# Moving the first feed-forward gate/up matmuls and the final layer norms into the last attention batch, with the closing head-merge steps respaced across all engines

A Trainium2 kernel in raw Bass, reviewed for correctness before it was run.

## The reference

~~~python
import numpy as np
import jax
import jax.numpy as jnp
def _softmax(x, axis=-1):
    return jax.nn.softmax(x, axis=axis)
def _gelu(x):
    return jax.nn.gelu(x, approximate=True)
def _silu(x):
    return jax.nn.silu(x)
def _sigmoid(x):
    return jax.nn.sigmoid(x)
def _layernorm(x, axis=-1, eps=1e-05):
    m = jnp.mean(x, axis=axis, keepdims=True)
    v = jnp.var(x, axis=axis, keepdims=True)
    return (x - m) / jnp.sqrt(v + eps)
def _scatter_add(tgt, idx, src, axis=0):
    return tgt.at[idx].add(src)
def _segment_sum(src, seg, n):
    return jax.ops.segment_sum(src, seg, n)
kernel_name = 'mk_flamingo_gated_d2_seqx_r8_3cb2fe'
def setup_inputs(seed: int=0):
    np.random.seed(seed)
    _w = jnp.asarray
    def _rec_inputs():
        import jax
        import jax.numpy as jnp
        _rk = jax.random.key(seed)
        x = 7.22e-05 + 1 * jax.random.normal(jax.random.fold_in(_rk, 1), (4, 256, 256), jnp.float32)
        _lenS = 256 - jax.random.randint(jax.random.fold_in(_rk, 7), (4,), 0, max(1, 256 // 4) + 1, jnp.int32)
        _lenS2 = 256 - jax.random.randint(jax.random.fold_in(_rk, 8), (4,), 0, max(1, 256 // 4) + 1, jnp.int32)
        _ctx_2048P = jax.random.normal(jax.random.fold_in(_rk, 11), (4, 16, 256), jnp.float32)
        _ctx_2048c = jax.random.dirichlet(jax.random.fold_in(_rk, 511), 0.3 * jnp.ones((16,), jnp.float32), (4, 256))
        _ctx_2048t = jnp.einsum('bsk,bkd->bsd', _ctx_2048c, _ctx_2048P)
        _ctx_2048t = _ctx_2048t * jax.lax.rsqrt(jnp.mean(jnp.square(_ctx_2048t)) + 1e-12) * 0.953939
        ctx_2048 = 4.13588e-05 + 0.999923 * (_ctx_2048t + 0.3 * jax.random.normal(jax.random.fold_in(_rk, 611), (4, 256, 256), jnp.float32))
        _validS = jnp.arange(256)[None, :] < _lenS[:, None]
        _validS2 = jnp.arange(256)[None, :] < _lenS2[:, None]
        _causal = jnp.tril(jnp.ones((256, 256), dtype=bool))
        mask_BxS2_if1 = jnp.where(jnp.ones((4, 256), dtype=bool), 1, 0).astype(jnp.int32)
        _g = jax.random.normal(jax.random.fold_in(_rk, 9001), (2, 2), jnp.float32)
        _g = jnp.sign(_g) * jnp.maximum(jnp.abs(_g), 1.0) + (_g == 0) * 1.0
        g_xattn = _g[0]
        g_ffn = _g[1]
        return (x, ctx_2048, mask_BxS2_if1, g_xattn, g_ffn)
    x, ctx_2048, mask_BxS2_if1, g_xattn, g_ffn = _rec_inputs()
    def _L0_xattn_setup():
        import jax, jax.numpy as jnp
        import numpy as np
        B, S, DIM, HD = (4, 128, 256, 128)
        H = DIM // HD
        GN_EPS = 0.001
        def _decay_masks(n_heads, seq_len):
            gam = 1.0 - 2.0 ** (-5.0 - jnp.arange(n_heads, dtype=jnp.float32))
            idx = jnp.arange(seq_len, dtype=jnp.float32)
            expo = idx[None, :] - idx[:, None]
            D = jnp.where(expo[None, :, :] <= 0, gam[:, None, None] ** expo[None, :, :], 0.0)
            return D / jnp.sqrt(D.sum(axis=-1))[:, None, :]
        key = jax.random.key(seed)
        ks = jax.random.split(key, 8)
        x = jax.random.normal(ks[0], (B, S, DIM), dtype=jnp.float32)
        k = jax.random.normal(ks[1], (B, S, DIM), dtype=jnp.float32)
        v = jax.random.normal(ks[2], (B, S, DIM), dtype=jnp.float32)
        Wh = jax.random.normal(ks[3], (H, HD, HD), dtype=jnp.float32) / np.sqrt(HD)
        wg_w = jax.random.normal(ks[4], (DIM, DIM), dtype=jnp.float32) / np.sqrt(DIM)
        wo_w = jax.random.normal(ks[5], (DIM, DIM), dtype=jnp.float32) / np.sqrt(DIM)
        gn_gamma = jnp.ones((DIM,), dtype=jnp.float32)
        gn_beta = jnp.zeros((DIM,), dtype=jnp.float32)
        return {'x': x, 'k': k, 'v': v, 'Wh': Wh, 'wg_w': wg_w, 'wo_w': wo_w, 'gn_gamma': gn_gamma, 'gn_beta': gn_beta}
    _L0_xattn_all = _L0_xattn_setup()
    _L0_xattn_in = {k: v for k, v in _L0_xattn_all.items() if k in ('Wh', 'wg_w', 'wo_w', 'gn_gamma', 'gn_beta')}
    del _L0_xattn_all
    def _L0_ffn_setup():
        import jax, jax.numpy as jnp
        import numpy as np
        B, S, H, I, E = (2, 256, 256, 176, 8)
        TOP_K = 2
        key = jax.random.key(seed)
        k0, k1, k2, k3, k4 = jax.random.split(key, 5)
        scale = float(np.sqrt(2.0 / (H + I)))
        return {'hidden_states': jax.random.normal(k0, (B, S, H), dtype=jnp.float32), 'router_w': jax.random.normal(k1, (E, H), dtype=jnp.float32) * H ** (-0.5), 'gate_w': jax.random.normal(k2, (E, I, H), dtype=jnp.float32) * scale, 'up_w': jax.random.normal(k3, (E, I, H), dtype=jnp.float32) * scale, 'down_w': jax.random.normal(k4, (E, H, I), dtype=jnp.float32) * scale}
    _L0_ffn_all = _L0_ffn_setup()
    _L0_ffn_in = {k: v for k, v in _L0_ffn_all.items() if k in ('router_w', 'gate_w', 'up_w', 'down_w')}
    del _L0_ffn_all
    def _L1_xattn_setup():
        import jax, jax.numpy as jnp
        import numpy as np
        D_MODEL = 256
        N_HEADS = 32
        N_GROUPS = 8
        HEAD_DIM = D_MODEL // N_HEADS
        BATCH, SEQ = (2, 128)
        NEG_INF = float('-inf')
        key = jax.random.key(seed)
        ks = jax.random.split(key, 9)
        s = 0.02
        return {'Q': jax.random.normal(ks[0], (BATCH, SEQ, D_MODEL), jnp.float32), 'K': jax.random.normal(ks[1], (BATCH, SEQ, D_MODEL), jnp.float32), 'V': jax.random.normal(ks[2], (BATCH, SEQ, D_MODEL), jnp.float32), 'attention_mask': jnp.ones((BATCH, SEQ), jnp.int32), 'w_q': jax.random.normal(ks[3], (D_MODEL, D_MODEL), jnp.float32) * s, 'w_k': jax.random.normal(ks[4], (HEAD_DIM * N_GROUPS, D_MODEL), jnp.float32) * s, 'w_v': jax.random.normal(ks[5], (HEAD_DIM * N_GROUPS, D_MODEL), jnp.float32) * s, 'w_o': jax.random.normal(ks[6], (D_MODEL, D_MODEL), jnp.float32) * s, 'b_o': jnp.zeros((D_MODEL,), jnp.float32)}
    _L1_xattn_all = _L1_xattn_setup()
    _L1_xattn_in = {k: v for k, v in _L1_xattn_all.items() if k in ('w_q', 'w_k', 'w_v', 'w_o', 'b_o')}
    del _L1_xattn_all
    def _L1_ffn_setup():
        import jax, jax.numpy as jnp
        import numpy as np
        def _sparsify_2to4(h):
            B, S, I = h.shape
            g = h.reshape(B, S, I // 4, 4)
            a = jnp.abs(g)
            _, idx = jax.lax.top_k(a, 2)
            pos = jnp.arange(4)
            mask = (pos == idx[..., 0:1]) | (pos == idx[..., 1:2])
            return (g * mask.astype(g.dtype)).reshape(B, S, I)
        key = jax.random.key(seed)
        k1, k2, k3, k4 = jax.random.split(key, 4)
        B, S, H, I = (4, 256, 256, 1024)
        x = jax.random.normal(k1, (B, S, H), dtype=jnp.float32)
        w_gate = jax.random.normal(k2, (H, I), dtype=jnp.float32) / np.sqrt(H)
        w_up = jax.random.normal(k3, (H, I), dtype=jnp.float32) / np.sqrt(H)
        w_down = jax.random.normal(k4, (I, H), dtype=jnp.float32) / np.sqrt(I)
        return {'x': x, 'w_gate': w_gate, 'w_up': w_up, 'w_down': w_down}
    _L1_ffn_all = _L1_ffn_setup()
    _L1_ffn_in = {k: v for k, v in _L1_ffn_all.items() if k in ('w_gate', 'w_up', 'w_down')}
    del _L1_ffn_all
    return {'x': x, 'ctx_2048': ctx_2048, 'mask_BxS2_if1': mask_BxS2_if1, 'g_xattn': g_xattn, 'g_ffn': g_ffn, 'L0_xattn_Wh': _L0_xattn_in['Wh'], 'L0_xattn_wg_w': _L0_xattn_in['wg_w'], 'L0_xattn_wo_w': _L0_xattn_in['wo_w'], 'L0_xattn_gn_gamma': _L0_xattn_in['gn_gamma'], 'L0_xattn_gn_beta': _L0_xattn_in['gn_beta'], 'L0_ffn_router_w': _L0_ffn_in['router_w'], 'L0_ffn_gate_w': _L0_ffn_in['gate_w'], 'L0_ffn_up_w': _L0_ffn_in['up_w'], 'L0_ffn_down_w': _L0_ffn_in['down_w'], 'L1_xattn_w_q': _L1_xattn_in['w_q'], 'L1_xattn_w_k': _L1_xattn_in['w_k'], 'L1_xattn_w_v': _L1_xattn_in['w_v'], 'L1_xattn_w_o': _L1_xattn_in['w_o'], 'L1_xattn_b_o': _L1_xattn_in['b_o'], 'L1_ffn_w_gate': _L1_ffn_in['w_gate'], 'L1_ffn_w_up': _L1_ffn_in['w_up'], 'L1_ffn_w_down': _L1_ffn_in['w_down']}
def reference(x, ctx_2048, mask_BxS2_if1, g_xattn, g_ffn, L0_xattn_Wh, L0_xattn_wg_w, L0_xattn_wo_w, L0_xattn_gn_gamma, L0_xattn_gn_beta, L0_ffn_router_w, L0_ffn_gate_w, L0_ffn_up_w, L0_ffn_down_w, L1_xattn_w_q, L1_xattn_w_k, L1_xattn_w_v, L1_xattn_w_o, L1_xattn_b_o, L1_ffn_w_gate, L1_ffn_w_up, L1_ffn_w_down):
    import jax
    import jax.numpy as jnp
    def _L0_xattn_ref(x, k, v, Wh, wg_w, wo_w, gn_gamma, gn_beta):
        import jax, jax.numpy as jnp
        import numpy as np
        B, S, DIM, HD = (4, 128, 256, 128)
        H = DIM // HD
        GN_EPS = 0.001
        def _decay_masks(n_heads, seq_len):
            gam = 1.0 - 2.0 ** (-5.0 - jnp.arange(n_heads, dtype=jnp.float32))
            idx = jnp.arange(seq_len, dtype=jnp.float32)
            expo = idx[None, :] - idx[:, None]
            D = jnp.where(expo[None, :, :] <= 0, gam[:, None, None] ** expo[None, :, :], 0.0)
            return D / jnp.sqrt(D.sum(axis=-1))[:, None, :]
        b, s, dim = x.shape
        h, hd, _ = Wh.shape
        xh = x.reshape(b, s, h, hd)
        kh = k.reshape(b, s, h, hd)
        vh = v.reshape(b, s, h, hd)
        Q = jnp.einsum('bshd,hde->bshe', xh, Wh)
        K = jnp.einsum('bshd,hde->bshe', kh, Wh)
        V = jnp.einsum('bshd,hde->bshe', vh, Wh)
        scores = jnp.einsum('bshe,bthe->bhst', Q, K) / jnp.sqrt(jnp.float32(hd))
        Dn = _decay_masks(h, s)
        masked = scores * Dn[None, :, :, :]
        A = jnp.maximum(jnp.abs(masked.sum(axis=0)), 1.0)
        O = jnp.einsum('hst,bthe->bshe', A, V).reshape(b, s, dim)
        mu = O.mean(axis=-1, keepdims=True)
        var = O.var(axis=-1, keepdims=True)
        Y = (O - mu) / jnp.sqrt(var + GN_EPS) * gn_gamma + gn_beta
        W = jax.nn.relu(x @ wg_w)
        return W * Y @ wo_w
    def _L0_ffn_ref(hidden_states, router_w, gate_w, up_w, down_w):
        import jax, jax.numpy as jnp
        import numpy as np
        B, S, H, I, E = (2, 256, 256, 176, 8)
        TOP_K = 2
        b, s, h = hidden_states.shape
        e = router_w.shape[0]
        x = hidden_states.reshape(-1, h)
        logits = jnp.einsum('th,eh->te', x, router_w)
        top_vals, top_idx = jax.lax.top_k(logits, TOP_K)
        top_w = jax.nn.softmax(top_vals, axis=-1)
        expert = top_idx[:, 0]
        weight = top_w[:, 0]
        gate = jnp.einsum('th,eih->eti', x, gate_w)
        up = jnp.einsum('th,eih->eti', x, up_w)
        act = jax.nn.silu(gate) * up
        out_e = jnp.einsum('eti,ehi->eth', act, down_w)
        combine = jax.nn.one_hot(expert, e, dtype=x.dtype) * weight[:, None]
        out = jnp.einsum('eth,te->th', out_e, combine)
        return out.reshape(b, s, h)
    def _L1_xattn_ref(Q, K, V, attention_mask, w_q, w_k, w_v, w_o, b_o):
        import jax, jax.numpy as jnp
        import numpy as np
        D_MODEL = 256
        N_HEADS = 32
        N_GROUPS = 8
        HEAD_DIM = D_MODEL // N_HEADS
        BATCH, SEQ = (2, 128)
        NEG_INF = float('-inf')
        B, S, D = Q.shape
        G, HG, HD = (N_GROUPS, N_HEADS // N_GROUPS, HEAD_DIM)
        q = (Q @ w_q.T).reshape(B, S, G, HG, HD)
        k = (K @ w_k.T).reshape(B, S, G, HD)
        v = (V @ w_v.T).reshape(B, S, G, HD)
        scale = jnp.sqrt(jnp.float32(HD))
        scores = jnp.einsum('bnghd,bmgd->bnghm', q, k) / scale
        pad = (attention_mask == 0)[:, None, None, None, :]
        scores = jnp.where(pad, NEG_INF, scores)
        causal = jnp.tril(jnp.ones((S, S), bool))[None, :, None, None, :]
        scores = jnp.where(causal, scores, NEG_INF)
        attn = jax.nn.softmax(scores, axis=-1)
        out = jnp.einsum('bnghm,bmgd->bnghd', attn, v).reshape(B, S, D)
        return out @ w_o.T + b_o
    def _L1_ffn_ref(x, w_gate, w_up, w_down):
        import jax, jax.numpy as jnp
        import numpy as np
        def _sparsify_2to4(h):
            B, S, I = h.shape
            g = h.reshape(B, S, I // 4, 4)
            a = jnp.abs(g)
            _, idx = jax.lax.top_k(a, 2)
            pos = jnp.arange(4)
            mask = (pos == idx[..., 0:1]) | (pos == idx[..., 1:2])
            return (g * mask.astype(g.dtype)).reshape(B, S, I)
        h = jax.nn.silu(jnp.einsum('bsh,hi->bsi', x, w_gate)) * jnp.einsum('bsh,hi->bsi', x, w_up)
        h_sparse = _sparsify_2to4(h)
        return jnp.einsum('bsi,ih->bsh', h_sparse, w_down)
    x = x + jnp.tanh(g_xattn[0]) * _L0_xattn_ref(_layernorm(x, axis=-1), ctx_2048, ctx_2048, L0_xattn_Wh, L0_xattn_wg_w, L0_xattn_wo_w, L0_xattn_gn_gamma, L0_xattn_gn_beta)
    x = x + jnp.tanh(g_ffn[0]) * _L0_ffn_ref(_layernorm(x, axis=-1), L0_ffn_router_w, L0_ffn_gate_w, L0_ffn_up_w, L0_ffn_down_w)
    x = x + jnp.tanh(g_xattn[1]) * _L1_xattn_ref(_layernorm(x, axis=-1), ctx_2048, ctx_2048, mask_BxS2_if1, L1_xattn_w_q, L1_xattn_w_k, L1_xattn_w_v, L1_xattn_w_o, L1_xattn_b_o)
    x = x + jnp.tanh(g_ffn[1]) * _L1_ffn_ref(_layernorm(x, axis=-1), L1_ffn_w_gate, L1_ffn_w_up, L1_ffn_w_down)
    return x
_drawn_inputs = setup_inputs
def setup_inputs(seed=0):
    import zlib
    import numpy as np
    out = dict(_drawn_inputs(seed))
    spreads = {'g_ffn': (-1.0, 0.538),
     'L0_xattn_gn_gamma': (1.0, 0.2),
     'L0_xattn_gn_beta': (0.0, 0.1),
     'L1_xattn_b_o': (0.0, 0.1)}
    factors = {'L1_xattn_w_q': 8.0, 'L1_xattn_w_k': 8.0}
    for name, (base, spread) in spreads.items():
        noise = np.random.default_rng([zlib.crc32(name.encode()), seed]).standard_normal(out[name].shape)
        drawn = base * np.exp(spread * noise) if base else spread * noise
        out[name] = jnp.asarray(drawn.astype(out[name].dtype))
    for name, factor in factors.items():
        out[name] = (out[name] * factor).astype(out[name].dtype)
    return out
~~~

## The kernel before

This version passed the check below.

Parts that the change does not touch are left out, as marked.

~~~python
import numpy as np
import concourse.bass as bass
from concourse import mybir
from contextlib import ExitStack
P = 128
BATCH, SEQ, DIM = 4, 256, 256
TOKENS = BATCH * SEQ
TILES = TOKENS // P
KT = DIM // P
HALF_ORDER = tuple(range(0, TILES, 2)) + tuple(range(1, TILES, 2))
UNIT = 512
UNITS = TOKENS // UNIT
UNIT_TILES = UNIT // P
RET_HEADS, RET_HD = 2, 128
EXPERTS, EXPERT_I = 8, 176
SLOTS = TILES + EXPERTS - 1
SORTED_LOADS = (0, 2, 7)
EXPERT_R = EXPERT_I - P
HEADS, GROUPS, HD = 32, 8, 8
PER_GROUP = HEADS // GROUPS
QUADS = 4
HALVES = GROUPS // QUADS
FFN_I = 1024
FFN_MT = FFN_I // P
FFN_BLOCKS = FFN_I // 4 // P
LEAD = 12
QUERIES_AT = 10
NORM_STEPS, LATE_NORM_STEPS = (13, 15, 17, 19), (3, 4, 6, 7)
NEGATE_AT = 15
LN_EPS, GN_EPS = 1e-5, 1e-3
MASKED = -float(2.0 ** 100)
DEAD = -3.0e38
def build_program(nc, a, out):
    F32, F32R, BF16, I32 = mybir.dt.float32, mybir.dt.float32r, mybir.dt.bfloat16, mybir.dt.int32
    ALU = mybir.AluOpType
    ACT = mybir.ActivationFunctionType
    AX = mybir.AxisListType.X
    ctx = ExitStack()
    with ctx:
        def sb(name, shape, dt=F32):
            return ctx.enter_context(nc.sbuf_tensor(name, shape, dt))
        sems = {}
        def sem(name):
            if name not in sems:
                sems[name] = ctx.enter_context(nc.semaphore(name))
            return sems[name]
        x_sb = sb("x_sb", [P, TILES, DIM])
        ctxT = sb("ctxT", [P, KT, TOKENS])
        gamma = sb("gamma", [P, DIM])
        beta = sb("beta", [P, DIM])
        router = sb("router", [P, KT, EXPERTS])
        e_gu = sb("e_gu", [P, KT, EXPERTS, 2 * EXPERT_I])
# ... lines 53 to 58 left out
        f_flat = e_gu[:, :, :, :].rearrange("p t e n -> p (t e n)")
        f_gate = f_flat[:, 0:KT * FFN_I].rearrange("p (t n) -> p t n", t=KT)
        f_up = f_flat[:, KT * FFN_I:2 * KT * FFN_I].rearrange("p (t n) -> p t n", t=KT)
        f_down = e_down[:, :, :]
        gates = sb("gates", [P, 4])
# ... lines 64 to 80 left out
        xn = sb("xn", [P, 2, DIM])
        xT = sb("xT", [P, KT, TOKENS])
        logit = sb("logit", [P, TILES, EXPERTS])
        r_a = sb("r_a", [P, TILES, EXPERTS])
# ... lines 85 to 94 left out
        sact = sb("sact", [P, 2, EXPERT_I])
        silu = sb("silu", [P, 2, UNIT])
        prod = sb("prod", [P, 2, UNIT])
        vaug = sb("vaug", [P, TILES, GROUPS, 32])
        mx = sb("mx", [P, 2, 2, QUADS, HALVES, PER_GROUP])
# ... lines 100 to 126 left out
        with ExitStack() as early:
            def brief(name, shape):
                return early.enter_context(nc.sbuf_tensor(name, shape, F32))
# ... lines 130 to 136 left out
        avT = (prod, amat[:, :, :])
        cmps = ctxT[:, :, :].rearrange("p t n -> p (t n)").bitcast(BF16).rearrange("p (c n) -> p c n", n=UNIT)
        cmp1, cmp2, cmp3 = cmps[:, 0:3, :], cmps[:, 3:5, :], cmps[:, 5, :]
        wins = amat[:, :, :].rearrange("p h n -> p (h n)").bitcast(BF16).rearrange("p (c n) -> p c n", n=UNIT)
        x_sorted = nc.dram_tensor("x_sorted", (SLOTS * P, DIM), F32, kind="Internal").ap()
        y_sorted = nc.dram_tensor("y_sorted", (SLOTS * P, DIM), F32, kind="Internal").ap()
        banks = [ctx.enter_context(nc.psum_tensor(f"bank{i}", [P, UNIT], F32)) for i in range(8)]
        KINDS = {"main": (0, 1, 2, 3), "turn": (4, 5), "tok": (6, 7),
                 "max": (0, 1, 2), "exp": (3, 4, 5), "wide": (0, 1, 2, 3, 4, 5),
                 "turn1": (6,), "tok1": (7,), "last": (6, 7)}
        fills, occupant, turns = {}, {}, {}
        def acquire(pe, stage, i, kind):
            n = turns.get(kind, 0)
            turns[kind] = n + 1
# ... lines 151 to 156 left out
            return fills[stage, i]
        def filled(eng, stage, i):
            eng.wait_ge(sem(stage + "_ready"), i + 1)
            return fills[stage, i]
        def ready(ins, stage):
            ins.then_inc(sem(stage + "_ready"), 1)
        def taken(ins, stage):
            ins.then_inc(sem(stage + "_taken"), 1)
        def score_fill(n):
            q, c = divmod(n, 12)
# ... lines 167 to 172 left out
        def load(eng, name, dst, src):
            eng.dma_start(dst, src).then_inc(sem("in_" + name), 16)
        def loaded(eng, name, n=1):
            eng.wait_ge(sem("in_" + name), 16 * n)
        block = ctx.enter_context(nc.Block())
        @block.tensor
        def _(pe):
            def mm(dst, lhsT, rhs, first, last):
                return pe.matmul(dst, lhsT, rhs, start=first, stop=last)
            def ln_turn(layer, k, kind="turn"):
                dst = acquire(pe, f"ln{layer}", k, kind)
                pe.wait_ge(sem(f"xn{layer}"), k + 1)
# ... lines 185 to 187 left out
                ready(ins, f"ln{layer}")
            def turn_pair(stage, i, src, kind):
                dst = acquire(pe, stage, i, kind)
                for t in range(KT):
# ... lines 192 to 197 left out
            for i in range(4):
                h, u = divmod(i, UNITS)
                dst = acquire(pe, "rq", i, "main")
                pe.wait_ge(sem("ln0_taken"), UNIT_TILES * (u + 1))
                ready(mm(dst, wh[:, h, :], xT[:, h, u * UNIT:(u + 1) * UNIT], True, True), "rq")
            for i in range(4):
# ... lines 204 to 244 left out
            def logits(k):
                dst = acquire(pe, "log", 0, "main") if k == 0 else fills["log", 0]
                cols = slice(HALF_ORDER[k] * EXPERTS, (HALF_ORDER[k] + 1) * EXPERTS)
                pe.wait_ge(sem("ln1_taken"), k + 1)
                for t in range(KT):
                    ins = mm(dst[:, cols], xT[:, t, tile_cols(HALF_ORDER[k])], router[:, t, :], t == 0, t == KT - 1)
                if k == TILES - 1:
                    ready(ins, "log")
            gate(1)
            loaded(pe, "wo0")
            loaded(pe, "router")
            for k in range(TILES + 4):
                if k < TILES:
# ... lines 258 to 263 left out
                if 3 <= k < TILES + 3:
                    ln_turn(1, k - 3)
                if k >= 4:
                    logits(k - 4)
            pe.wait_ge(sem("onehot_made"), 1)
            loaded(pe, "tri")
            dst = acquire(pe, "rank", 0, "main")[:, 0:(TILES + 1) * EXPERTS].rearrange("p (k e) -> p k e", e=EXPERTS)
            pe.matmul(dst[:, 0:TILES, :], tri[:, 0, :], onehot16[:, :, :], start=True, stop=False, skip_group_check=True)
            for k in range(TILES):
                later = TILES - k
                ins = pe.matmul(dst[:, k + 1:TILES + 1, :], tri[:, 1, :],
                                onehot16[:, k, :].unsqueeze(1).to_broadcast([P, later, EXPERTS]),
                                start=False, stop=(k == TILES - 1), skip_group_check=True)
            ready(ins, "rank")
            def queries(b, n):
                if n in (QUERIES_AT, QUERIES_AT + 2):
                    ln_turn(2, 2 * b + (n - QUERIES_AT) // 2, "turn1")
                if n != QUERIES_AT + 4:
                    return
                seq = slice(b * SEQ, (b + 1) * SEQ)
                dst = acquire(pe, "qp", b, "tok1")
                pe.wait_ge(sem("ln2_taken"), 2 * b + 2)
                for q in range(HALVES):
                    for t in range(KT):
                        ins = mm(dst[:, q * SEQ:(q + 1) * SEQ], wq[:, t, tile_cols(q)], xT[:, t, seq], t == 0, t == KT - 1)
                ready(ins, "qp")
            def query_stack(b, one):
                s = b % 2
                pe.wait_ge(sem("qp_taken"), b + 1)
                for q in range(HALVES):
                    for h in range(2):
                        dst = acquire(pe, "qs", 4 * b + 2 * q + h, one)
                        for e in range(2):
                            hg = 2 * h + e
                            mm(dst[:, e * SEQ:(e + 1) * SEQ], selr[:, hg * P:(hg + 1) * P], qhi[:, s, q, :], True, False)
                            ins = mm(dst[:, e * SEQ:(e + 1) * SEQ], selr[:, (4 + hg) * P:(5 + hg) * P], qlo[:, s, q, :], False, True)
                        ready(ins, "qs")
            def keys(b, one):
                s = b % 2
                seq = slice(b * SEQ, (b + 1) * SEQ)
                dst = acquire(pe, "kp", b, one)
                if b == 0:
                    loaded(pe, "w1", 4)
                for t in range(KT):
                    ins = mm(dst[:, 0:SEQ], wk[:, t, :], ctxT[:, t, seq], t == 0, t == KT - 1)
                ready(ins, "kp")
                dst = acquire(pe, "vp", b, one)
                for r in range(2):
                    for t in range(KT):
                        w = GROUPS * HD
                        ins = mm(dst[:, r * w:(r + 1) * w], ctxT[:, t, tile_cols(2 * b + r)], wv[:, t, :], t == 0, t == KT - 1)
                ready(ins, "vp")
                if b == 0:
                    pe.wait_ge(sem("sel_made"), 2)
                    pe.wait_ge(sem("padrow_made"), 1)
                pe.wait_ge(sem("kp_taken"), b + 1)
                for q in range(HALVES):
                    dst = acquire(pe, f"ks{q}", b, one)
                    mm(dst[:, 0:SEQ], selr[:, (8 + q) * P:(9 + q) * P], khl[:, s, :], True, False)
                    ready(mm(dst[:, 0:SEQ], padselr[:, :], padrow[:, seq], False, True), f"ks{q}")
            def scores(b, n):
                s = b % 2
# ... lines 326 to 329 left out
                if n == 0:
                    if b == 0:
                        loaded(pe, "caus", 2)
                dst = acquire(pe, "sa", 24 * b + n, "max").rearrange("p (j m) -> p j m", m=(nt + 1) * P)
                pe.matmul(dst, qst[:, s, q, hg, tile_cols(nt)], kblk[s][q][:, quads, 0:(nt + 1) * P],
                          start=True, stop=False, skip_group_check=True)
                diagonal = dst[:, :, nt * P:(nt + 1) * P]
                ready(pe.matmul(diagonal, identb[:, :], causb[:, 0:diagonal.shape[1], :], start=False, stop=True,
                                skip_group_check=True), "sa")
            def neg_turn(b, kind):
                s = b % 2
                for nt in range(2):
                    dst = acquire(pe, "nmT", 2 * b + nt, kind)
                    pe.wait_ge(sem("nm_made"), 2 * b + nt + 1)
                    ready(pe.transpose(dst[0:2 * HEADS, 0:P], nmx[:, s, nt, :].bitcast(F32), ident[:, :]), "nmT")
            def weights(b, n):
                s = b % 2
                q, j, mt, heads = weight_fill(n)
                if n == 0:
                    pe.wait_ge(sem("max_rows"), 16 * 2 * (b + 1))
                dst = acquire(pe, "sb", 24 * b + n, "exp")
                ready(mm(dst, kblk[s][q][:, j, tile_cols(mt)], qst[:, s, q, heads, mt * P:SEQ], True, True), "sb")
            def values(b, i):
                q, nt = divmod(i, 2)
                if nt == 0:
                    pe.wait_ge(sem("causal_done"), 8 * b + 4 * q + 4)
                dst = acquire(pe, "av", 4 * b + i, "wide")
                pe.wait_ge(sem("vp_taken"), b + 1)
                for mt in range(nt + 1):
                    for j in range(QUADS):
                        rhs = pt0[q][:, j, :, tile_cols(nt)] if mt == 0 else pt1[q][:, j, :, :]
                        ins = pe.matmul(dst[32 * j:32 * j + 32, :], vaug[:, 2 * b + mt, 4 * q + j, :], rhs,
                                        start=(mt == 0), stop=(mt == nt), skip_group_check=True)
                ready(ins, "av")
            def finish(b, n):
                nt, c = divmod(n, 6)
                i = 2 * b + nt
                if c < PER_GROUP:
                    f = 4 * i + c
                    dst = acquire(pe, "avT", f, "turn1")
                    if c == 0:
                        pe.wait_ge(sem("av_taken"), 4 * b + 2 + nt + 1)
                    for q in range(HALVES):
                        ins = pe.transpose(dst[:, tile_cols(q)], avT[nt][:, q, c * P:(c + 1) * P], ident[:, :])
                    ready(ins, "avT")
                elif c == PER_GROUP:
                    pe.wait_ge(sem("avT_taken"), 4 * i + 4)
                    turn_pair("atT", i, att[:, i % 2, :], "turn1")
                else:
                    dst = acquire(pe, "res2", i, "tok1")[:, 0:DIM]
                    pe.wait_ge(sem("atT_taken"), i + 1)
                    for t in range(KT):
                        ins = mm(dst, actT[:, i % 2, t, :], wo1[:, t, :], t == 0, t == KT - 1)
                    ready(ins, "res2")
            keys(0, "main")
            def slot_turn(i):
                if i in SORTED_LOADS:
                    pe.wait_ge(sem(f"sorted_loaded{SORTED_LOADS.index(i)}"), 16)
                turn_pair("sx", i, sorted_x[:, i, :], "turn")
            def slot_gate_up(i):
                expert = pe.value_load(slot_expert[0:1, i:i + 1], min_val=0, max_val=EXPERTS - 1)
                dst = acquire(pe, "sg", i, "main")[:, 0:2 * EXPERT_I]
                pe.wait_ge(sem("sx_taken"), i + 1)
                for t in range(KT):
                    ins = mm(dst, sT[:, i % 2, t, :], e_gu[:, t, bass.ds(expert, 1), :].rearrange("p e n -> p (e n)"),
                             t == 0, t == KT - 1)
                ready(ins, "sg")
                return expert
            def slot_act_turn(i):
                dst = acquire(pe, "sa_t", i, "turn")
                pe.wait_ge(sem("sg_taken"), i + 1)
                pe.transpose(dst[:, 0:P], sact[:, i % 2, 0:P], ident[:, :])
                ready(pe.transpose(dst[0:EXPERT_R, P:2 * P], sact[:, i % 2, P:EXPERT_I], ident[:, :]), "sa_t")
            def slot_down(i, expert):
                dst = acquire(pe, "sy", i, "tok")[:, 0:DIM]
                pe.wait_ge(sem("sa_t_taken"), i + 1)
                one = bass.ds(expert, 1)
                mm(dst, sT[:, 2 + i % 2, 0, :], e_down[:, one, :].rearrange("p e n -> p (e n)"), True, False)
                ready(mm(dst, sT[0:EXPERT_R, 2 + i % 2, 1, :], e_down2[:, one, :].rearrange("p e n -> p (e n)"), False, True), "sy")
            pe.wait_ge(sem("slots_made"), 1)
            loaded(pe, "e", 4)
            slot_turn(0)
            slot_turn(1)
# ... lines 413 to 422 left out
            keys(1, "main")
            for n in range(QUERIES_AT, QUERIES_AT + 6, 2):
                queries(0, n)
            query_stack(0, "main")
            for n in range(24):
                scores(0, n)
                queries(1, n)
            query_stack(1, "exp")
            neg_turn(0, "turn1")
            for n in range(LEAD):
                scores(1, n)
            for b in range(BATCH):
                for n in range(24):
                    if b + 1 < BATCH and n + LEAD < 24:
                        scores(b + 1, n + LEAD)
                    weights(b, n)
                    if b >= 1 and n % 2 == 1:
                        finish(b - 1, n // 2)
                    if b + 2 < BATCH:
                        queries(b + 2, n)
                    if b == BATCH - 1 and n in NORM_STEPS:
                        ln_turn(3, NORM_STEPS.index(n), "tok1")
                    if n == NEGATE_AT and b + 1 < BATCH:
                        neg_turn(b + 1, "turn1")
                if b + 2 < BATCH:
                    keys(b + 2, "wide")
                    query_stack(b + 2, "wide")
                for i in range(4):
                    values(b, i)
                    for n in range(i * LEAD // 4, (i + 1) * LEAD // 4):
                        if b + 2 < BATCH:
                            scores(b + 2, n)
            def half_piece(stage, w, g, j):
                u, blk = divmod(g, FFN_BLOCKS)
                us = slice(u * UNIT, (u + 1) * UNIT)
                c = j * 2 * P + blk * P
                dst = acquire(pe, stage, 4 * g + j, "wide")
                for t in range(KT):
                    ins = mm(dst, w[:, t, c:c + P], xT[:, t, us], t == 0, t == KT - 1)
                ready(ins, stage)
            def gate_up(g, j):
                half_piece("fg", f_gate, g, j)
                half_piece("fu", f_up, g, j)
            def down(k, kind):
                u, c = k // UNIT_TILES, (k % UNIT_TILES) * P
                dst = acquire(pe, "res3", k, kind)[:, 0:DIM]
                for m in range(FFN_MT):
                    ins = mm(dst, hs[u][:, m, c:c + P], f_down[:, m, :], m == 0, m == FFN_MT - 1)
                ready(ins, "res3")
            pe.wait_ge(sem("ln3_taken"), UNIT_TILES)
            loaded(pe, "f", 3)
            for n in range(8):
                half_piece("fg", f_gate, n // 4, n % 4)
                if 2 * n < 12:
                    finish(BATCH - 1, 2 * n)
                half_piece("fu", f_up, n // 4, n % 4)
                if 2 * n < 12:
                    finish(BATCH - 1, 2 * n + 1)
                if n in LATE_NORM_STEPS:
                    ln_turn(3, UNIT_TILES + LATE_NORM_STEPS.index(n), "turn1")
            pe.wait_ge(sem("ln3_taken"), TILES)
            for j in range(4):
                gate_up(2, j)
            for j in range(4):
                gate_up(3, j)
            pe.wait_ge(sem("hs_made"), 8)
            for k in range(UNIT_TILES):
                down(k, "last")
            pe.wait_ge(sem("hs_made"), 16)
            for k in range(UNIT_TILES, TILES):
                down(k, "wide")
        @block.sync
        def _(sp):
            for k in range(0, TILES, 2):
                load(sp, f"x{k}", x_sb[:, k:k + 2, :], a["x"][k:k + 2].rearrange("k p n -> p k n"))
                if k == 0:
                    load(sp, "ident", ident[:, :], a["ident"])
            load(sp, "wh", wh[:, :, :], a["wh"])
            for u in range(UNITS):
                us = slice(u * UNIT, (u + 1) * UNIT)
                load(sp, f"ctx{u}", ctxT[:, :, us], a["ctxT"][:, :, us])
            load(sp, "gates", gates[:, 0:2], a["g_x"])
            load(sp, "gates", gates[:, 2:4], a["g_f"])
            load(sp, "decay", decay[:, :, :], a["decay"])
            load(sp, "wg", wg[:, :, :], a["wg"])
# ... lines 508 to 540 left out
            sp.wait_ge(sem("y_back3"), 32)
            load(sp, "f", f_gate, a["f_gate"])
            load(sp, "f", f_up, a["f_up"])
            load(sp, "f", f_down, a["f_down"])
            for b in range(BATCH):
                sp.wait_ge(sem("nmT_taken"), 2 * b + 2)
                for piece in range(2):
                    rows = slice(piece * HEADS, (piece + 1) * HEADS)
                    dst = qst[24 + piece:P:32, b % 2, :, :, :]
                    sp.dma_start(dst.rearrange("p q h n -> p (q h) n").bitcast(F32),
# ... lines 551 to 632 left out
        def _(act):
            def ln_turn(layer, k):
                src = filled(act, f"ln{layer}", k)
                tile = HALF_ORDER[k] if layer == 1 else k
# ... lines 637 to 689 left out
            def queries(b, n):
                if n in (QUERIES_AT, QUERIES_AT + 2):
                    ln_turn(2, 2 * b + (n - QUERIES_AT) // 2)
                if n != QUERIES_AT + 4:
                    return
# ... lines 695 to 739 left out
            def exponentials(b, n):
                q, j, mt, heads = weight_fill(n)
                src = filled(act, "sb", 24 * b + n)
                if n == 0 and b == 0:
                    act.wait_ge(sem("padcol_made"), 1)
                    act.wait_ge(sem("x2"), TILES)
                if n % 12 == 0 and b >= 1:
                    act.wait_ge(sem("av_ready"), 4 * b - 2 + n // 6)
                dst = pt0[q][:, j, heads, :] if mt == 0 else pt1[q][:, j, :, :]
                key = 2 * b + mt
                taken(act.activation(dst, src.rearrange("p (h n) -> p h n", n=SEQ - mt * P), ACT.Exp,
                                     bias=padcol[:, key:key + 1], scale=float(HD) ** -0.5), "sb")
            def value_turn(b):
                for q in range(HALVES):
                    for nt in range(2):
                        src = filled(act, "av", 4 * b + 2 * q + nt)
                        if b >= 1:
                            act.wait_ge(sem("avT_ready"), 8 * (b - 1) + 4 * nt + 4)
                        taken(act.activation(avT[nt][:, q, :], src, ACT.Copy), "av")
            def finish(b, n):
                nt, c = divmod(n, 6)
                i = 2 * b + nt
                if c == PER_GROUP:
# ... lines 763 to 774 left out
            for b in range(BATCH):
                for n in range(24):
                    exponentials(b, n)
                    if b >= 1 and n % 2 == 1:
                        finish(b - 1, n // 2)
                    if b + 2 < BATCH:
                        queries(b + 2, n)
                    if b == BATCH - 1 and n in NORM_STEPS:
                        ln_turn(3, NORM_STEPS.index(n))
                    if n == NEGATE_AT and b + 1 < BATCH:
                        neg_turn(b + 1)
                if b + 2 < BATCH:
                    keys(b + 2)
                    query_stack(b + 2)
                value_turn(b)
            def magnitude(i):
                g, j = divmod(i, 4)
                act.wait_ge(sem("fu_taken"), i + 1)
                if g >= 2 and j == 0:
                    act.wait_ge(sem("compared"), 3 * (g - 1))
                u, blk = divmod(g, FFN_BLOCKS)
                act.activation(absh[g % 2][:, j, :], hs[u][:, 4 * blk + j, :], ACT.Abs).then_inc(sem("abs_made"), 1)
            for i in range(4 * FFN_BLOCKS * UNITS):
                src = filled(act, "fg", i)
                if i >= 2:
                    act.wait_ge(sem("fu_taken"), i - 1)
                taken(act.activation(silu[:, i % 2, :], src, ACT.Silu), "fg")
                for c in range(2 * i, min(2 * i + 2, 12)):
                    finish(BATCH - 1, c)
                if i in LATE_NORM_STEPS:
                    ln_turn(3, UNIT_TILES + LATE_NORM_STEPS.index(i))
                if i >= 1:
                    magnitude(i - 1)
            magnitude(4 * FFN_BLOCKS * UNITS - 1)
        @block.vector
        def _(dve):
            stats_done = [0]
            def stat(layer, k, src):
                stats_done[0] += 1
                dve.bn_stats(stats[:, layer, k, :], src).then_inc(sem("stats"), 1)
                dve.wait_ge(sem("stats"), stats_done[0])
                dve.bn_aggr(mv[:, layer, k, :], stats[:, layer, k, :]).then_inc(sem(f"mv{layer}"), 1)
            def norm(layer, k):
                dve.wait_ge(sem(f"rstd{layer}"), k + 1)
                if k >= 2:
                    dve.wait_ge(sem(f"ln{layer}_ready"), k - 1)
                elif layer:
                    dve.wait_ge(sem(f"ln{layer - 1}_ready"), TILES - 1 + k)
                tile = HALF_ORDER[k] if layer == 1 else k
                dst = xn1[:, tile, :] if layer == 1 else xn[:, k % 2, :]
                dve.tensor_scalar(dst, x_sb[:, tile, :], mv[:, layer, k, 0:1], rstd[:, layer, k:k + 1],
                                  ALU.subtract, ALU.mult).then_inc(sem(f"xn{layer}"), 1)
            for k in range(TILES + 2):
                if k < TILES:
                    if k % 2 == 0:
                        loaded(dve, f"x{k}")
                    stat(0, k, x_sb[:, k, :])
                if k >= 2:
                    norm(0, k - 2)
            loaded(dve, "decay")
            dve.wait_ge(sem("a_set"), 1)
            for h in range(RET_HEADS):
# ... lines 837 to 839 left out
                for n, (o, w, d) in enumerate(((0, 2 * P, 0), (2 * P, P, 3 * P))):
                    dve.scalar_tensor_tensor(out=amat[:, h, d:d + w], in0=aneg[:, h, o:o + w], scalar=-1.0,
                                             in1=aneg[:, h, o:o + w], op0=ALU.mult, op1=ALU.max)\
                       .then_inc(sem("a_abs"), 1)
                    dve.wait_ge(sem("a_abs"), 2 * h + n + 1)
                    dve.tensor_scalar(amat[:, h, d:d + w], amat[:, h, d:d + w], 1.0, None, ALU.max)\
                       .then_inc(sem("a_made"), 1)
            def residual(stage, k, g):
                tile = HALF_ORDER[k] if stage == "res0" else k
                dve.scalar_tensor_tensor(out=x_sb[:, tile, :], in0=filled(dve, stage, k)[:, 0:DIM], scalar=tg[:, g:g + 1],
                                         in1=x_sb[:, tile, :], op0=ALU.mult, op1=ALU.add)\
                   .then_inc(sem(stage + "_taken"), 1)
            loaded(dve, "sel", 3)
            loaded(dve, "small")
            dve.tensor_scalar(padrow[:, :], mask_row, 0.0, MASKED, ALU.is_equal, ALU.mult)\
               .then_inc(sem("padrow_made"), 1)
# ... lines 856 to 861 left out
            def gn_scale(k):
                dve.wait_ge(sem("rstd4"), k + 1)
                dve.wait_ge(sem("gn_z"), k + 1)
                dve.scalar_tensor_tensor(out=o_sb[:, HALF_ORDER[k], :], in0=o_sb[:, HALF_ORDER[k], :], scalar=rstd[:, 4, k:k + 1], in1=beta[:, :],
                                         op0=ALU.mult, op1=ALU.add).then_inc(sem("gn_y"), 1)
            loaded(dve, "gamma", 2)
            dve.wait_ge(sem("tanh"), 1)
            dve.wait_ge(sem("ro_taken"), 2)
# ... lines 870 to 874 left out
            for k in range(TILES + 2):
                if k < TILES:
# ... lines 877 to 880 left out
                    taken(dve.scalar_tensor_tensor(out=att[:, k % 2, :], in0=src, scalar=0.0, in1=o_sb[:, HALF_ORDER[k], :],
                                                   op0=ALU.max, op1=ALU.mult), "rg")
                if k + 2 == TILES // 2:
                    dve.wait_ge(sem("ro_taken"), 4)
# ... lines 885 to 900 left out
            def each(v, n, axis=2):
                shape = [P, v.shape[1], n] if axis == 2 else [P, n, v.shape[1]]
                return v.unsqueeze(axis).to_broadcast(shape)
            src = filled(dve, "log", 0)[:, 0:TILES * EXPERTS].rearrange("p (k e) -> p k e", e=EXPERTS)
# ... lines 905 to 990 left out
            def negate(b):
# ... lines 992 to 995 left out
                for nt in range(2):
# ... lines 997 to 999 left out
                    dve.scalar_tensor_tensor(out=nmx[:, s, nt, HEADS:2 * HEADS], in0=m, scalar=-1.0,
                                             in1=nmx[:, s, nt, 0:HEADS].bitcast(F32), op0=ALU.mult,
                                             op1=ALU.subtract).then_inc(sem("nm_made"), 1)
            def finish(b, n):
                nt, c = divmod(n, 6)
                i = 2 * b + nt
                if c == 0 and i >= 2:
                    dve.wait_ge(sem("atT_ready"), i - 1)
                if c < PER_GROUP:
# ... lines 1009 to 1016 left out
                elif c > PER_GROUP:
# ... lines 1018 to 1020 left out
                    stat(3, i, x_sb[:, i, :])
            loaded(dve, "bo")
            dve.tensor_scalar(bo_t[:, :], bo[:, :], tg[:, 1:2], None, ALU.mult).then_inc(sem("bo_made"), 1)
            def queries(b, n):
# ... lines 1025 to 1043 left out
            for b in range(BATCH):
# ... lines 1045 to 1047 left out
                for n in range(24):
                    if b + 1 < BATCH and n + LEAD < 24:
                        row_maxima(b + 1, n + LEAD)
                        if n + LEAD == 23:
                            negate(b + 1)
                    if b >= 1 and n % 2 == 1:
                        finish(b - 1, n // 2)
                    if b + 2 < BATCH:
                        queries(b + 2, n)
                    if b == BATCH - 1 and n + 2 in NORM_STEPS:
                        norm(3, NORM_STEPS.index(n + 2))
                if b + 2 < BATCH:
                    key_low(b + 2)
                    spread_keys(b + 2)
            def sparsify(g, step):
                u, blk = divmod(g, FFN_BLOCKS)
                m = absh[g % 2]
                if step == 0:
# ... lines 1066 to 1074 left out
                elif step == 1:
# ... lines 1076 to 1079 left out
                       .then_inc(sem("wins"), 1)
                    dve.tensor_tensor(out=wins[:, 3, :], in0=cmp1[:, 2, :], in1=cmp2[:, 1, :], op=ALU.add)\
                       .then_inc(sem("wins"), 1)
                    dve.wait_ge(sem("wins"), 7 * g + 3)
                    dve.tensor_tensor(out=wins[:, 0, :], in0=wins[:, 0, :], in1=cmp3[:, :], op=ALU.add)\
                       .then_inc(sem("wins"), 1)
                    dve.tensor_tensor(out=wins[:, 1, :], in0=wins[:, 1, :], in1=cmp1[:, 0, :], op=ALU.subtract)\
                       .then_inc(sem("wins"), 1)
                    dve.tensor_tensor(out=wins[:, 2, :], in0=wins[:, 2, :], in1=cmp1[:, 1, :], op=ALU.subtract)\
                       .then_inc(sem("wins"), 1)
                    dve.tensor_tensor(out=wins[:, 3, :], in0=wins[:, 3, :], in1=cmp3[:, :], op=ALU.add)\
                       .then_inc(sem("wins"), 1)
                else:
                    if step == 2:
                        dve.wait_ge(sem("wins"), 7 * g + 7)
                    for j in (2 * step - 4, 2 * step - 3):
                        op, least = ((ALU.is_ge, 2.0), (ALU.is_ge, 1.0), (ALU.is_ge, 0.0), (ALU.is_le, 1.0))[j]
                        h = hs[u][:, 4 * blk + j, :]
                        dve.scalar_tensor_tensor(out=h, in0=wins[:, j, :], scalar=least, in1=h,
                                                 op0=op, op1=ALU.mult).then_inc(sem("hs_made"), 1)
            for g in range(FFN_BLOCKS * UNITS):
                for j in range(4):
                    i = 4 * g + j
                    u, blk = divmod(g, FFN_BLOCKS)
                    if 2 * i < 12:
                        finish(BATCH - 1, 2 * i)
                    src = filled(dve, "fu", i)
                    dve.wait_ge(sem("fg_taken"), i + 1)
                    taken(dve.tensor_tensor(out=hs[u][:, 4 * blk + j, :], in0=src, in1=silu[:, i % 2, :], op=ALU.mult), "fu")
                    if 2 * i < 12:
                        finish(BATCH - 1, 2 * i + 1)
                    if i + 1 in LATE_NORM_STEPS:
                        norm(3, UNIT_TILES + LATE_NORM_STEPS.index(i + 1))
                    if g >= 1:
                        sparsify(g - 1, j)
            for step in range(4):
                sparsify(FFN_BLOCKS * UNITS - 1, step)
                residual("res3", step, 3)
            for k in range(UNIT_TILES, TILES):
                residual("res3", k, 3)
def shape_constants():
    f = np.float32
    gam = (f(1.0) - f(2.0) ** (f(-5.0) - np.arange(RET_HEADS, dtype=f))).astype(f)
    idx = np.arange(SEQ, dtype=f)
    expo = idx[None, :] - idx[:, None]
    low = expo <= 0
    D = np.where(low[None], gam[:, None, None] ** np.where(low, expo, 0)[None], 0).astype(f)
    Dn = D / np.sqrt(D.sum(axis=-1, dtype=f))[:, None, :] / np.sqrt(f(RET_HD))
    G = Dn.transpose(0, 2, 1)
    decay = np.concatenate([G[:, :P, :], G[:, P:, P:]], axis=2).transpose(1, 0, 2)
    sel = np.zeros((P, 11, P), f)
    for j in range(QUADS):
        for d in range(HD):
            for hg in range(PER_GROUP):
                row = j * 32 + hg * HD + d
# ... lines 1135 to 1151 left out
    caus = np.tile(later, (1, 4)).astype(f)
# ... lines 1153 to 1155 left out
def kernel(**inputs):
# ... lines 1157 to 1167 left out
    arrays = {
# ... lines 1169 to 1188 left out
        "bo": everywhere(i["L1_xattn_b_o"]),
        "f_gate": ffn_cols(i["L1_ffn_w_gate"]),
        "f_up": ffn_cols(i["L1_ffn_w_up"]),
        "f_down": by_rows(i["L1_ffn_w_down"].reshape(FFN_BLOCKS, P, 4, DIM).transpose(0, 2, 1, 3).reshape(FFN_I, DIM)),
    }
    arrays.update(shape_constants())
# ... lines 1195 to 1198 left out
    args = {n[3:-5]: nc.dram_tensor(n, v.shape, _mybir.dt.from_np(v.dtype), kind="ExternalInput").ap()
            for n, v in arrays.items()}
    out = nc.dram_tensor("out_0_dram", (TILES, P, DIM), _mybir.dt.float32, kind="ExternalOutput").ap()
# ... lines 1202 to 1205 left out
~~~

## The change

The change fills idle TensorE time in the last attention batch. The layer norms of the first four tiles move to steps 3–9, and the first three feed-forward pieces (`fg` 0, `fu` 0, `fg` 1) are computed one K-half at a time on the score banks, which no longer serve scores. The last batch's value matmuls move to the `exp` banks so that those early results can stay in place. The remaining `finish` steps and late norms are respaced on TensorE, ScalarE and VectorE to match.

~~~diff
--- before.py
+++ after.py
@@ -24,9 +24,10 @@
 FFN_MT = FFN_I // P
 FFN_BLOCKS = FFN_I // 4 // P
 LEAD = 12
 QUERIES_AT = 10
-NORM_STEPS, LATE_NORM_STEPS = (13, 15, 17, 19), (3, 4, 6, 7)
+NORM_STEPS, LATE_NORM_STEPS = (3, 5, 7, 9), (3, 4, 6, 8)
+EARLY_STEPS = (12, 14, 16, 18, 20, 22)
 NEGATE_AT = 15
 LN_EPS, GN_EPS = 1e-5, 1e-3
 MASKED = -float(2.0 ** 100)
 DEAD = -3.0e38
@@ -352,9 +353,9 @@
             def values(b, i):
                 q, nt = divmod(i, 2)
                 if nt == 0:
                     pe.wait_ge(sem("causal_done"), 8 * b + 4 * q + 4)
-                dst = acquire(pe, "av", 4 * b + i, "wide")
+                dst = acquire(pe, "av", 4 * b + i, "wide" if b + 1 < BATCH else "exp")
                 pe.wait_ge(sem("vp_taken"), b + 1)
                 for mt in range(nt + 1):
                     for j in range(QUADS):
                         rhs = pt0[q][:, j, :, tile_cols(nt)] if mt == 0 else pt1[q][:, j, :, :]
@@ -380,8 +381,26 @@
                     pe.wait_ge(sem("atT_taken"), i + 1)
                     for t in range(KT):
                         ins = mm(dst, actT[:, i % 2, t, :], wo1[:, t, :], t == 0, t == KT - 1)
                     ready(ins, "res2")
+            def half_piece(stage, w, g, j):
+                u, blk = divmod(g, FFN_BLOCKS)
+                us = slice(u * UNIT, (u + 1) * UNIT)
+                c = j * 2 * P + blk * P
+                dst = acquire(pe, stage, 4 * g + j, "wide")
+                for t in range(KT):
+                    ins = mm(dst, w[:, t, c:c + P], xT[:, t, us], t == 0, t == KT - 1)
+                ready(ins, stage)
+            def early_step(n):
+                stage, w, j = (("fg", f_gate, 0), ("fu", f_up, 0), ("fg", f_gate, 1))[n // 2]
+                if n == 0:
+                    pe.wait_ge(sem("ln3_taken"), UNIT_TILES)
+                    loaded(pe, "f", 3)
+                dst = acquire(pe, stage, j, "max") if n % 2 == 0 else fills[stage, j]
+                t = n % 2
+                ins = mm(dst, w[:, t, j * 2 * P:j * 2 * P + P], xT[:, t, 0:UNIT], t == 0, t == KT - 1)
+                if t == KT - 1:
+                    ready(ins, stage)
             keys(0, "main")
             def slot_turn(i):
                 if i in SORTED_LOADS:
                     pe.wait_ge(sem(f"sorted_loaded{SORTED_LOADS.index(i)}"), 16)
@@ -443,24 +462,18 @@
                     if b == BATCH - 1 and n in NORM_STEPS:
                         ln_turn(3, NORM_STEPS.index(n), "tok1")
                     if n == NEGATE_AT and b + 1 < BATCH:
                         neg_turn(b + 1, "turn1")
+                    if b == BATCH - 1 and n in EARLY_STEPS:
+                        early_step(EARLY_STEPS.index(n))
                 if b + 2 < BATCH:
                     keys(b + 2, "wide")
                     query_stack(b + 2, "wide")
                 for i in range(4):
                     values(b, i)
                     for n in range(i * LEAD // 4, (i + 1) * LEAD // 4):
                         if b + 2 < BATCH:
                             scores(b + 2, n)
-            def half_piece(stage, w, g, j):
-                u, blk = divmod(g, FFN_BLOCKS)
-                us = slice(u * UNIT, (u + 1) * UNIT)
-                c = j * 2 * P + blk * P
-                dst = acquire(pe, stage, 4 * g + j, "wide")
-                for t in range(KT):
-                    ins = mm(dst, w[:, t, c:c + P], xT[:, t, us], t == 0, t == KT - 1)
-                ready(ins, stage)
             def gate_up(g, j):
                 half_piece("fg", f_gate, g, j)
                 half_piece("fu", f_up, g, j)
             def down(k, kind):
@@ -468,19 +481,18 @@
                 dst = acquire(pe, "res3", k, kind)[:, 0:DIM]
                 for m in range(FFN_MT):
                     ins = mm(dst, hs[u][:, m, c:c + P], f_down[:, m, :], m == 0, m == FFN_MT - 1)
                 ready(ins, "res3")
-            pe.wait_ge(sem("ln3_taken"), UNIT_TILES)
-            loaded(pe, "f", 3)
-            for n in range(8):
-                half_piece("fg", f_gate, n // 4, n % 4)
-                if 2 * n < 12:
-                    finish(BATCH - 1, 2 * n)
+            for n in range(1, 8):
+                if n >= 2:
+                    half_piece("fg", f_gate, n // 4, n % 4)
+                    finish(BATCH - 1, 2 * n - 3)
                 half_piece("fu", f_up, n // 4, n % 4)
-                if 2 * n < 12:
-                    finish(BATCH - 1, 2 * n + 1)
-                if n in LATE_NORM_STEPS:
+                if n <= 6:
+                    finish(BATCH - 1, 2 * n - 2)
+                if n in LATE_NORM_STEPS[0:3]:
                     ln_turn(3, UNIT_TILES + LATE_NORM_STEPS.index(n), "turn1")
+            ln_turn(3, TILES - 1, "turn1")
             pe.wait_ge(sem("ln3_taken"), TILES)
             for j in range(4):
                 gate_up(2, j)
             for j in range(4):
@@ -798,14 +810,16 @@
                 src = filled(act, "fg", i)
                 if i >= 2:
                     act.wait_ge(sem("fu_taken"), i - 1)
                 taken(act.activation(silu[:, i % 2, :], src, ACT.Silu), "fg")
-                for c in range(2 * i, min(2 * i + 2, 12)):
-                    finish(BATCH - 1, c)
-                if i in LATE_NORM_STEPS:
+                if 1 <= i <= 6:
+                    finish(BATCH - 1, 2 * i - 2)
+                if i in LATE_NORM_STEPS[0:3]:
                     ln_turn(3, UNIT_TILES + LATE_NORM_STEPS.index(i))
                 if i >= 1:
                     magnitude(i - 1)
+                if i == 7:
+                    ln_turn(3, TILES - 1)
             magnitude(4 * FFN_BLOCKS * UNITS - 1)
         @block.vector
         def _(dve):
             stats_done = [0]
@@ -1100,15 +1114,14 @@
             for g in range(FFN_BLOCKS * UNITS):
                 for j in range(4):
                     i = 4 * g + j
                     u, blk = divmod(g, FFN_BLOCKS)
-                    if 2 * i < 12:
-                        finish(BATCH - 1, 2 * i)
                     src = filled(dve, "fu", i)
                     dve.wait_ge(sem("fg_taken"), i + 1)
                     taken(dve.tensor_tensor(out=hs[u][:, 4 * blk + j, :], in0=src, in1=silu[:, i % 2, :], op=ALU.mult), "fu")
-                    if 2 * i < 12:
-                        finish(BATCH - 1, 2 * i + 1)
+                    if 1 <= i <= 6:
+                        finish(BATCH - 1, 2 * i - 2)
+                        finish(BATCH - 1, 2 * i - 1)
                     if i + 1 in LATE_NORM_STEPS:
                         norm(3, UNIT_TILES + LATE_NORM_STEPS.index(i + 1))
                     if g >= 1:
                         sparsify(g - 1, j)
~~~

## The check

The check is the build for the chip, then a run in the instruction-level simulator with its race detector on. The run must end, and the outputs must be finite and agree with the reference within bounds. The ways it can end:

A. it passes
B. a data race: two accesses to the same memory (SBUF, PSUM or DRAM) that nothing orders, a PSUM bank conflict among them
C. a semaphore race: a wait that different increments can meet, or an increment or clear that is not ordered with a wait and can change what the wait sees
D. deadlock or hang: instructions wait on each other for ever, whether the build finds the cycle, the simulator stops, or the run times out
E. NaN or inf turns up in an output or on the way
F. wrong values: finite, but they differ from the reference by more than the check allows
G. a read of memory that was never written or still holds another tile's data, or an access out of bounds
H. the build refuses the kernel: no space, an operand or instruction that the hardware rules do not allow, or a check of the builder such as low-precision accumulation
I. the chip stops the program with an error

## The review, before the run

**Banks.** `max` has served 96 score fills, so the early pieces take banks 0, 1 and 2. Their last occupants are `av` 8, 9 and 10, because `wide` stood at 24 when batch 2's values ran. `value_turn(2)` drains those. `exp` has served 4 + 96 fills, so `av` 12–15 take banks 4, 5, 3, 4. `av` 15 needs `av` 12 taken, and ScalarE takes it as soon as it is ready. `avT_ready` >= 20 and 24 are met by step 19.

`wide` resumes at 28: `fu` 1 on bank 4, `fg` 2 on 5, `fu` 2 on 0 (after `fg` 0), `fg` 3 on 1 (after `fu` 0), `fu` 3 on 2 (after `fg` 1), `fg` 4 on 3. No early result is overwritten before it is taken, and no acquire waits on a later consumer.

**Split accumulation.** Each early piece opens with `t == 0` and closes two steps later. Matmuls in between write banks 3–7 only. The Trainium skill's PSUM page limits the `first_mm` clear to its own bank and quadrants, so the partial sum survives. The slice `j * 2 * P` equals `half_piece`'s columns at `blk` 0.

**Early norms.** VectorE runs `norm(3, 0..3)` at steps 1, 3, 5, 7; TensorE and ScalarE turn them at 3, 5, 7, 9. Tiles 0–3 got their statistics in batches 1 and 2. `ln2_ready` >= 7 and 8 was met in batch 1, so `xn` is free. Bank 7 carries `ln3` 0–3 between `res2` 3 and `res2` 4 (step 11). `early_step(0)` at step 12 waits for `ln3_taken` >= 4, reached at step 9. The `xT` columns written were last read by `qp`, earlier in TensorE order.

**Aliased buffers.** `fu_ready` >= 1 now fires at step 18, before `values(3, ...)`, so it no longer proves that attention buffers are free. VectorE also waits `fg_taken` >= `i + 1` before writing `hs`. ScalarE's first Silu follows `value_turn(3)`, which waited for all 16 `av` fills. That covers `hs` and `absh` even if they overlay the probability tiles.

`wins` overlays `amat`, which is `avT[1]`. Its last transposes are `finish(3, 6..9)`. VectorE passes `finish(3, 9)` at `i` = 5, before `sparsify(0, 1)` in the same trip. The visible `wins` writes are in step 1; step 0 appears to write only the comparison buffers.

**Finish schedule.** TensorE issues 0; 1, 2; 3, 4; 5, 6; 7, 8; 9, 10; 11 for `n` = 1..7: each once, in order. VectorE runs pairs at `i` = 1..6. ScalarE calls only even indices; its visible branch `if c == PER_GROUP:` needs 4 and 10, reached at `i` = 3 and 6.

Tight places:
- `ln_turn(3, 4)` needs `atT` 6 taken (ScalarE `i` = 3) and `xn3` >= 5 (VectorE `i` = 2).
- `ln_turn(3, 5)` needs `avT_taken` >= 29, given at VectorE `i` = 4; that needs only `fu` 4, already issued, and Silu 4.
- `ln_turn(3, 6)` needs `atT` 7 taken at ScalarE `i` = 6.
- `norm(3, 7)` runs at VectorE `i` = 7, after tile 7's statistics at `i` = 6. ScalarE waits for it after Silu 7 and `magnitude(6)`, neither of which needs it.

No cycle appears. Ready and taken counters each have one producer engine and rise in index order.

**Least trust.** The producer of `rstd3` is not shown. If ScalarE made it in `finish` at `c` = 5, dropping the odd calls would leave `rstd3` short of 7 and hang `norm(3, 6)`. If another engine made tiles 0–3 only midway through batch 3, the early norms would hang. Statistics come in tile order in batches 1 and 2, and the ScalarE loop runs Exp throughout, so a producer elsewhere that follows `mv3` is likelier.

**Numerics.** The operands, dtypes and accumulation order are unchanged.

A 0.84, B 0.04, C 0.01, D 0.06, E 0.005, F 0.015, G 0.01, H 0.015, I 0.005

Forecast: A

## The result

The version passed the check. It also gave the right result on a Trainium2 chip.

## An earlier try

An earlier version of this change deadlocked:

~~~text
DeadlockException: Deadlock detected!
simulate(): machine quiescent with 5 timeline(s) still parked — deadlock:
  core 0 I-2101: parked on SemWait { wait: SyncWait { sync_type: semaphore, id: 187, ant_name: Some("ln3_taken"), wait_mode: sem_ge_imm, wait_value: Some(8), wait_reg: None }, receive_overhead_ns: 12 }
  core 0 I-2311: parked on SemWait { wait: SyncWait { sync_type: semaphore, id: 195, ant_name: Some("res3_taken"), wait_mode: sem_ge_imm, wait_value: Some(1), wait_reg: None }, receive_overhead_ns: 0 }
  core 0 I-3340: parked on SemWait { wait: SyncWait { sync_type: semaphore, id: 189, ant_name: Some("fg_ready"), wait_mode: sem_ge_imm, wait_value: Some(9), wait_reg: None }, receive_overhead_ns: 4 }
  core 0 I-4371: parked on SemWait { wait: SyncWait { sync_type: semaphore, id: 190, ant_name: Some("fu_ready"), wait_mode: sem_ge_imm, wait_value: Some(9), wait_reg: None }, receive_overhead_ns: 11 }
  core 0 I-4481: parked on SemWait { wait: SyncWait { sync_type: semaphore, id: 96, ant_name: Some("barrier_Pool_Activation_PE_DVE_SP_gather"), wait_mode: sem_ge_imm, wait_value: Some(4), wait_reg: None }, receive_overhead_ns: 8 }
  Core 0: PE waits for ACT, ACT waits for PE.
[cut]
~~~

From that version to this one:

~~~diff
--- before.py
+++ after.py
@@ -483,19 +483,19 @@
                     ins = mm(dst, hs[u][:, m, c:c + P], f_down[:, m, :], m == 0, m == FFN_MT - 1)
                 ready(ins, "res3")
             for n in range(1, 8):
                 if n >= 2:
                     half_piece("fg", f_gate, n // 4, n % 4)
                     finish(BATCH - 1, 2 * n - 3)
                 half_piece("fu", f_up, n // 4, n % 4)
                 if n <= 6:
                     finish(BATCH - 1, 2 * n - 2)
-                if n in LATE_NORM_STEPS:
+                if n in LATE_NORM_STEPS[0:3]:
                     ln_turn(3, UNIT_TILES + LATE_NORM_STEPS.index(n), "turn1")
             ln_turn(3, TILES - 1, "turn1")
             pe.wait_ge(sem("ln3_taken"), TILES)
             for j in range(4):
                 gate_up(2, j)
             for j in range(4):
                 gate_up(3, j)
             pe.wait_ge(sem("hs_made"), 8)
             for k in range(UNIT_TILES):
@@ -807,22 +807,24 @@
                 u, blk = divmod(g, FFN_BLOCKS)
                 act.activation(absh[g % 2][:, j, :], hs[u][:, 4 * blk + j, :], ACT.Abs).then_inc(sem("abs_made"), 1)
             for i in range(4 * FFN_BLOCKS * UNITS):
                 src = filled(act, "fg", i)
                 if i >= 2:
                     act.wait_ge(sem("fu_taken"), i - 1)
                 taken(act.activation(silu[:, i % 2, :], src, ACT.Silu), "fg")
                 if 1 <= i <= 6:
                     finish(BATCH - 1, 2 * i - 2)
-                if i in LATE_NORM_STEPS:
+                if i in LATE_NORM_STEPS[0:3]:
                     ln_turn(3, UNIT_TILES + LATE_NORM_STEPS.index(i))
                 if i >= 1:
                     magnitude(i - 1)
+                if i == 7:
+                    ln_turn(3, TILES - 1)
             magnitude(4 * FFN_BLOCKS * UNITS - 1)
         @block.vector
         def _(dve):
             stats_done = [0]
             def stat(layer, k, src):
                 stats_done[0] += 1
                 dve.bn_stats(stats[:, layer, k, :], src).then_inc(sem("stats"), 1)
                 dve.wait_ge(sem("stats"), stats_done[0])
                 dve.bn_aggr(mv[:, layer, k, :], stats[:, layer, k, :]).then_inc(sem(f"mv{layer}"), 1)
~~~

## Why

The earlier try decides where the danger lay. The diff from it leaves the constants alone, so `LATE_NORM_STEPS` was already (3, 4, 6, 8).

In code order on TensorE, `fu` 7 and `ln_turn(3, TILES - 1, "turn1")` come first. Then comes `pe.wait_ge(sem("ln3_taken"), TILES)`, and only after it does `gate_up(2, 0)` issue `fg` 8. ScalarE's loop runs 16 trips. With the test `if i in LATE_NORM_STEPS:`, its `ln_turn(3, 7)` fell at `i` = 8, behind `src = filled(act, "fg", i)`, which waits for `fg_ready` >= 9.

TensorE therefore held `fg` 8 behind `ln3_taken` >= 8, and ScalarE held the eighth `ln3` take behind `fg` 8. The parked waits show these values: `ln3_taken` 8 and `fg_ready` 9, with "PE waits for ACT, ACT waits for PE". The waits on `fu_ready` 9 and `res3_taken` 1 depend on matmuls that TensorE issues after its own wait, and so are victims.

The present version moves that turn to `if i == 7:`. It stands after Silu 7 and `magnitude(6)`:
- Silu 7 needs `fg` 7 and `fu_taken` >= 6; `magnitude(6)` needs `fu_taken` >= 7.
- TensorE issues the turn once `norm(3, 7)` has run. VectorE runs that at `i` = 7, after `fu` 7 and Silu 7.
- Nothing in this chain needs `fg` 8, so `ln3_taken` reaches 8.

The TensorE line in that diff changes nothing: `range(1, 8)` never reaches 8. The ScalarE move is the repair.

The try also closes other doubts. VectorE's wait for `fu_ready` >= 9 is its trip `i` = 8, so `norm(3, 7)` was already behind it, and `rstd3` had reached 8. ScalarE had passed all of `value_turn(3)` and Silu 0 to 7. The early pieces, the bank choices, the respaced `finish` calls and the first seven `ln3` turns are the same in both versions, and none of them hung there.

**Banks.** The early `fg` 0, `fu` 0 and `fg` 1 take banks 0, 1, 2 from `max`, and stay there until Silu 0, the first `fu` trip and Silu 1 take them. `"wide" if b + 1 < BATCH else "exp"` puts `av` 12 to 15 on banks 4, 5, 3, 4. Left on `wide`, which stood at 28, they would have taken banks 4, 5, 0, 1. `av` 14 would then need `fg` 0 taken, while ScalarE reaches Silu 0 only after `value_turn(3)` has seen `av` 14 ready. That is a second cycle if `acquire`, whose body is left out, waits for the bank's last occupant (not run).

**Split accumulation.** `early_step` starts at `t == 0`, stops at `t == 1`, and keeps its bank through `fills[stage, j]`. The matmuls in between go to banks 3 to 7, so nothing restarts the open group. The matching output supports this.

**First norms.** `early_step(0)` at step 12 waits for `ln3_taken` >= 4; the fourth turn is at step 9. The norms run two steps before the turns.

The evidence does not settle which engine produces `rstd3`, how much slack each wait has, or whether the change is faster.

## On a chip

The chip run of this version gave the right result. The check's race detector looks for PSUM bank conflicts that nothing orders. On silicon, the Trainium skill's PSUM page says, two engines on one bank and quadrant at once raise an error and can corrupt data; what keeps them apart for the pieces moved here is the ready and taken semaphores in the code, and one correct chip run is evidence for that, not a proof at every timing.

## The review in hindsight

The forecast was right. The step that decided it is the last tight place: "ScalarE waits for it after Silu 7 and `magnitude(6)`, neither of which needs it." That is exactly the position that differs from the deadlocked try.

There is one real gap. The review never set `pe.wait_ge(sem("ln3_taken"), TILES)` against `fg` 8, the first piece TensorE issues after it. "No cycle appears" was correct, but it left unstated the constraint that ScalarE's last turn must come before its wait on `fg` 8. One trip later would have hung.

The place it trusted least, the producer of `rstd3`, turned out sound. In the earlier try VectorE got to its wait for `fu_ready` >= 9, which lies beyond `norm(3, 7)`.

## What to carry to other kernels

When work is rescheduled across several in-order engines, take each wait that one engine makes before its next batch of production, and check that every partner's matching increment stands before that partner's first wait on the new batch. In the try, a turn one trip too late on ScalarE closed a cycle with `ln3_taken` on TensorE. When one tuple of step numbers drives loops of different ranges, evaluate the membership test per engine: step 8 did nothing in TensorE's `range(1, 8)` and put the turn behind `fg` 8 in ScalarE's 16 trips.
